# A change to a kernel

A Trainium2 kernel in Tile. Each change is traced through the code before it is run; then its result is given, and at the end why.

## The inputs

From the reference program:

~~~python
kernel_name = 'mk_gnn_preln_d1_gnn_r16_673c24'
~~~

The reference program's inputs, by name, type and shape:

~~~text
x: float32 [1024, 512]
src: int32 [16384]
dst: int32 [16384]
L0_gnn_cond: float32 [16, 256, 512]
L0_gnn_bn_w: float32 [512]
L0_gnn_bn_b: float32 [512]
L0_gnn_gcn_in_w: float32 [512, 512]
L0_gnn_gcn_in_b: float32 [512]
L0_gnn_gcn_out_w: float32 [512, 512]
L0_gnn_gcn_out_b: float32 [512]
L0_gnn_Wq: float32 [4, 512, 512]
L0_gnn_Wk: float32 [4, 512, 512]
L0_gnn_Wv: float32 [4, 512, 512]
L0_gnn_Wo: float32 [4, 512, 512]
L0_gnn_ln2_w: float32 [4, 512]
L0_gnn_ln2_b: float32 [4, 512]
L0_gnn_ln3_w: float32 [4, 512]
L0_gnn_ln3_b: float32 [4, 512]
L0_gnn_geglu_w: float32 [4, 512, 4096]
L0_gnn_geglu_b: float32 [4, 4096]
L0_gnn_ffo_w: float32 [4, 2048, 512]
L0_gnn_ffo_b: float32 [4, 512]
~~~

## The kernel

This version passes the check below. Parts that the changes do not touch are left out, as marked.

~~~python
from contextlib import ExitStack, contextmanager, nullcontext
import concourse.bass as bass
import concourse.tile as tile
from concourse import mybir
from concourse.masks import make_identity
from concourse._compat import with_exitstack
F32 = mybir.dt.float32
F16 = mybir.dt.float16
BF16 = mybir.dt.bfloat16
F32R = mybir.dt.float32r
I32 = mybir.dt.int32
AF = mybir.ActivationFunctionType
OP = mybir.AluOpType
AX = mybir.AxisListType
P = 128
EPS = 1e-5
RSQRT_SEED = float(0x5F3759DF)
TINY = 2.0 ** -12
INWARD = 1.0 - 2.0 ** -13
# ... lines 20 to 46 left out
):
    nc = tc.nc
    pin = tc.keep_in_program_order
    N, D = x.shape
    E = src.shape[0]
    BS, M, DC = cond.shape
    L = Wq.shape[0]
    DFF = ffo_w.shape[1]
    H = 8
    DH = D // H
    NB = N // P
    KC = D // P
    HP = H // 2
    ET = E // P
# ... lines 61 to 69 left out
    rows = ctx.enter_context(tc.tile_pool(name="rows", bufs=1))
    small = ctx.enter_context(tc.tile_pool(name="small", bufs=4))
    dram = ctx.enter_context(tc.tile_pool(name="dram", bufs=1, space=bass.MemoryType.DRAM))
    psum = ctx.enter_context(tc.tile_pool(name="psum", bufs=8, space=bass.MemoryType.PSUM))
    @contextmanager
    def waiting_for(ins, engine):
        traced = nc.cur_bb.bb.instructions
        n = len(traced)
        yield
        for i in traced[n:]:
            if i.engine == engine:
                tc.add_manual_dep(i, ins.ins.name, mybir.DependencyInfo(
                    mybir.DependencyClass.Sync, mybir.DependencyReason.DATA))
    @contextmanager
    def in_order(engine):
        traced = nc.cur_bb.bb.instructions
        n = len(traced)
        before = next((i for i in reversed(traced) if i.engine == engine), None)
        yield
        for i in traced[n:]:
            if i.engine == engine:
                if before is not None:
                    tc.add_manual_dep(i, before.name, mybir.DependencyInfo(
                        mybir.DependencyClass.NoSync, mybir.DependencyReason.DATA))
                before = i
    def bank(name):
        return psum.tile([P, 512], F32, tag="bank", name=name)
    def t512(name, dtype=F32):
        return work.tile([P, 512], dtype, tag="t512", name=name)
    def slot(name):
        return slots.tile([P, 2, 512], F32, tag="slot", name=name)
    def slots_of(n, name):
        return [slot(f"{name}_{i}") for i in range(n)]
# ... lines 103 to 123 left out
        rsqrt.first = nc.vector.tensor_scalar(v, var, float(eps), None, OP.add)
# ... lines 125 to 149 left out
    def scaled(xts, mv, rstd, name, to=None):
        xns = []
        for i, xt in enumerate(xts):
            xn = to[i] if to else t512(f"xn_{name}_{i}")
            scaled.last = nc.vector.tensor_scalar(xn, xt, mv[:, 2 * i:2 * i + 1],
                                                  rstd[:, i:i + 1], OP.subtract, OP.mult)
            xns.append(xn)
# ... lines 157 to 159 left out
    def transposed(t, name, each=lambda ins: ins):
        pt = bank(f"tr_{name}")
        for k in range(4):
            transposed.last = each(nc.tensor.transpose(pt[:, k * P:(k + 1) * P],
# ... lines 164 to 170 left out
    gcols = const.tile([P, L * 2 * DFF // P], F32, name="gcols")
    dinv = const.tile([P, NB], F32, name="dinv")
    x_mean = const.tile([P, 2, NB], F32, name="x_mean")
    x_root, x_shift = (const.tile([P, NB], F32, name=n) for n in ("x_root", "x_shift"))
    c_dram = dram.tile([NB, P, NB, P], F32, name="c_dram")
    dinv_dram = dram.tile([NB, P], F32, name="dinv_dram")
    left_dram = dram.tile([NB, P, N], F32, name="left_dram")
    LN2W, LN2B, LN3W, LN3B = (i * L * KC for i in range(4))
    BNW = 4 * L * KC
    BNB = BNW + KC
    hall = hpool.tile([P, NB, D], F32, name="hall")
# ... lines 182 to 188 stand in the diff
        t.tensor_tensor(t2, b22, t1, OP.subtract)
        return (t_last or t).tensor_tensor(t4, b21, t2, OP.subtract)
    def sums_of_a(t, a11, a12, a21, a22, s1, s2, s4):
        t.tensor_tensor(s1, a21, a22, OP.add)
        t.tensor_tensor(a21, a11, a21, OP.subtract)
        t.tensor_tensor(s2, s1, a11, OP.subtract)
        return t.tensor_tensor(s4, a12, s2, OP.subtract)
    def halves_of(t):
        return t.rearrange("p (a b) -> p a b", a=2)
    def turn_cond(g, by=(0, 1), each=lambda ins: ins):
        t = slots_of(2, f"ct_0_{g}")
        for i, ctile in enumerate(raw_conds.pop(g)):
            pt = four(transposed(ctile, f"cond_{g}_{i}", each))
            for k in range(2):
                to, of = t[k][:, :, i * P:(i + 1) * P], pt[:, 2 * k:2 * k + 2, :]
                if by[k]:
                    nc.vector.tensor_copy(to, of)
                else:
                    nc.scalar.copy(to, of)
# ... lines 208 to 220 left out
    def load_cond(l, g):
        if g < NG:
            raw_x[l, g] = slots_of(2, f"ct_{l}_{g}")
# ... lines 224 to 226 left out
    left = None
    def blocks_of_w(w):
        return [w[k][:, :, d * M:(d + 1) * M] for d in range(2) for k in range(2)]
    def multiply(to, left, right, cols_of, start, each=lambda ins: ins):
        for n, (l0, l1, r0, r1) in enumerate(cols_of):
            at = to if len(cols_of) == 1 else to[:, n * (r1 - r0):(n + 1) * (r1 - r0)]
            for k in range(2):
                each(nc.tensor.matmul(at, left[:, k, l0:l1], right[:, k, r0:r1],
                                      start=start and n == 0 and k == 0,
                                      stop=n == len(cols_of) - 1 and k == 1,
                                      skip_group_check=True))
    def twelve_bits(t):
        return t.bitcast(F32R)
    def left_parts(x, name, t=None):
        parts = [slots_of(len(x), f"{n}_{name}") for n in ("ah", "al", "as")]
# ... lines 242 to 251 left out
    def right_parts(x, name, room=None):
        parts = [slots_of(len(x), f"{n}_{name}") for n in ("bh", "bl", "bs")]
# ... lines 254 to 267 left out
    def split_cond(l, g):
        if g < NG:
            if l == 0:
                save_cond(g)
            conds[g] = left_parts(raw_x.pop((l, g)), f"c_{l}_{g}")
    conds = {}
    def plain(to, left, c, right, of=range(KC)):
# ... lines 275 to 277 left out
    class Twelve:
        def __init__(self, name, left, c, right, to, by):
            self.name, self.left, self.c, self.right = name, left, c, right
            self.to, self.by = to, by
        def multiply(self, which, start, stop):
            left, right = self.left[which], self.right[which]
            for k in range(KC):
                pin(nc.tensor.matmul(self.bank,
                                     twelve_bits(left[k // 2])[:, k % 2,
                                                               self.c * P:(self.c + 1) * P],
                                     twelve_bits(right[k // 2])[:, k % 2, :],
                                     start=start and k == 0, stop=stop and k == KC - 1,
                                     skip_group_check=True))
        def begin(self):
            self.bank = bank(self.name)
            self.multiply(0, True, False)
            self.multiply(1, False, True)
            nc.scalar.mul(self.bank, self.bank, 1.0 + TINY)
        def end(self):
            self.multiply(2, False, True)
            if self.by:
                nc.vector.tensor_copy(self.to(), self.bank)
            else:
                nc.scalar.copy(self.to(), self.bank)
    def staggered(units, beside):
        for i, u in enumerate(units):
            u.begin()
            if i:
                units[i - 1].end()
            if i in beside:
                beside[i]()
        units[-1].end()
    def blocks_in(kept, g, name):
        def block(c):
            def to():
                if g not in kept:
                    kept[g] = slots_of(2, name)
                return kept[g][c // 2][:, c % 2, :]
            return to
        return block
    def keys(l, g, wk, n=0, by=(0, 1)):
        to = blocks_in(kTs, g, f"kT_{l}_{g}")
        return [Twelve(f"k_{l}_{g}_{c}", wk, c, conds[g], to(c), by[c % 2]) for c in range(n, KC)]
    def values(l, g, wv, n=0, by=(0, 1)):
        to = blocks_in(vs, g, f"v_{l}_{g}")
# ... lines 323 to 326 left out
    gp = graph.enter_context(tc.tile_pool(name="graph", bufs=1))
# ... lines 328 to 332 left out
    for nb in range(NB):
# ... lines 334 to 361 left out
    first = gp.tile([P, 2], F32, name="first")
# ... lines 363 to 368 left out
    high = gp.tile([ET, P], F32, name="high")
# ... lines 370 to 401 left out
    (_, load_act, load_pe, load_dve, _), (unsorted,) = nc.values_load_multi_w_load_instructions(total_out, min_val=0,
                                                                   max_val=2 * P)
# ... lines 404 to 411 left out
    for nb, xn in enumerate(scaled(xb, mean, root, "x", xb)):
        with tc.issue_after(cond_turned.ins):
            pt = transposed(xn, f"x{nb}")
        c0 = (nb % 4) * P
# ... lines 416 to 441 left out
    def project_steps(nb, hT, w, name, emit):
        ph = bank(f"hw_{name}_{nb}")
        c0 = (nb % 4) * P
# ... lines 445 to 451 left out
        for _ in project_steps(*args):
# ... lines 453 to 471 left out
        degrees.last = nc.tensor.matmul(pdeg[:, d:d + 1], of_d, ones, start=True, stop=True,
                                        skip_group_check=True)
# ... lines 474 to 516 left out
    def count_any():
        pe = bank("edges_any")
        for i, of in enumerate((edges_f[:, 2, :], high)):
# ... lines 520 to 525 left out
        for quarter in range(4):
            of = [bank(f"ca_{quarter}_{s}") for s in range(4)]
            n0 = quarter * 2 * P
            for t in range(ET):
                low = low_hot(t, f"la_{quarter}_{t}")
                for s in range(NB):
# ... lines 532 to 535 left out
                    c0 = s % 2 * 2 * P
# ... lines 537 to 539 left out
            for q in range(2):
                d = 2 * quarter + q
                c0 = (d % 2 * 2 + q) * P
# ... lines 543 to 592 left out
        for _ in steps:
# ... lines 594 to 606 left out
    with waiting_for(rsqrt.first, mybir.EngineType.PE):
# ... lines 608 to 610 left out
    def aggregate(parts, name, emit):
        for ds in [(0, 1), *((d,) for d in range(2, NB))]:
# ... lines 613 to 619 left out
            for d, to in zip(ds, pa):
                emit(d, to)
    def aggregate_turned(pa, counts, parts, sources, half, stop):
        for k in range(KC):
            for s in sources:
                for i, part in enumerate(parts):
                    nc.tensor.matmul(pa[k], part[s][:, k * P:(k + 1) * P],
                                     counts[s][:, half * 512:(half + 1) * 512],
                                     start=s == 0 and i == 0,
                                     stop=stop and s == sources[-1] and i == 1,
                                     skip_group_check=True)
            yield k
    def add_left_turned(left, rows, pas):
        for d in range(NB):
            nc.sync.dma_start(left.rearrange("p a b -> p (a b)"), left_dram[d])
            c0 = d % 4 * P
            for k in range(KC):
                for part in rows:
                    for s in range(NB):
                        nc.tensor.matmul(pas[d // 4][k][:, c0:c0 + P],
                                         part[s][:, k * P:(k + 1) * P], by_sources(left)[:, s, :],
                                         start=False, stop=False, skip_group_check=True)
    graph.close()
    parts_pool = graph.enter_context(tc.tile_pool(name="parts", bufs=NB))
    high_rows = [parts_pool.tile([P, 512], F32, tag="high", name=f"high_{nb}") for nb in range(NB)]
    parts_in = of_twelve_bits(high_rows), of_twelve_bits(rows_of("hs_low"))
    for nb in range(NB):
        own, hi = hs_in[nb], high_rows[nb]
        if nb == NB - 1:
            nc.scalar.mul(own, own, root[:, nb:nb + 1])
            nc.scalar.copy(parts_in[0][nb], own)
            last_low = nc.gpsimd.tensor_tensor(parts_in[1][nb], own, hi, OP.subtract)
        else:
            nc.scalar.mul(parts_in[0][nb], own, root[:, nb:nb + 1])
            nc.vector.scalar_tensor_tensor(parts_in[1][nb], own, root[:, nb:nb + 1], hi,
                                           OP.mult, OP.subtract)
    nc.gpsimd.tensor_copy(dinv, root)
    def into_h(d, pa):
        nc.vector.scalar_tensor_tensor(h[d], pa, root[:, d:d + 1], h[d], OP.mult, OP.add)
    def acc_tile(name):
        return accs.tile([P, 512], F32, tag="acc", name=name)
    def turn(xn, to_halves, c0, wcol, bcol, name, by=(0, 1), each=lambda ins: ins):
        pt = transposed(xn, name, each)
        for k in range(KC):
            to = to_halves[k // 2][:, k % 2, c0:c0 + P]
            of = pt[:, k * P:(k + 1) * P]
            w, b = cols[:, wcol + k:wcol + k + 1], cols[:, bcol + k:bcol + k + 1]
            if by[k % 2]:
# ... lines 668 to 679 stand in the diff
        banks = [bank(f"sc_{l}_{g}_{u}") for u in range(4)]
        for c2 in range(2):
            for a in range(2):
                for j in range(2):
                    pj = slice(j * DH, (j + 1) * DH)
                    for b in range(2):
                        pin(nc.tensor.matmul(
                            banks[2 * c2 + j][b * NPG:(b + 1) * NPG, a * M:(a + 1) * M],
                            qT[g // 4][c2][pj, a, c0 + b * NPG:c0 + (b + 1) * NPG],
                            kT[c2][pj, a, b * M:(b + 1) * M], start=True, stop=True))
        for u in range(4):
# ... lines 691 to 701 left out
            for a in range(2):
                scores.last = nc.vector.tensor_scalar(pr3[:, a, :], pr3[:, a, :], inv[:, a:a + 1],
# ... lines 704 to 706 left out
    def mix(l, g, probs, v, hooks, each=pin):
        po = bank(f"po_{l}_{g}")
# ... lines 709 to 738 left out
        parts = high, low, third = [t512(f"o{n}_{l}_{g}") for n in "hls"]
        mix.last = nc.scalar.mul(twelve_bits(high), po, INWARD * TINY)
        def rest():
            nc.vector.scalar_tensor_tensor(twelve_bits(low), high, -1.0 / TINY, po, OP.mult, OP.add)
            mix.last = nc.vector.tensor_tensor(twelve_bits(third), high, low, OP.subtract)
            return parts
        return rest
    def attn_out(l, g, left, right, each=lambda ins: ins):
        y, x = bank(f"oy_{l}_{g}"), bank(f"ox_{l}_{g}")
        for which, to in enumerate((y, y, x)):
# ... lines 749 to 758 left out
    def out_parts(l, wo):
        high = four_wide(f"oh_{l}")
# ... lines 761 to 789 left out
    class Quad:
        def __init__(self, l, r, c, left, right, f):
            self.n, self.c, self.f = f"{l}_{r}_{c}", c, f
            self.cv = l * 2 * DFF // P + r * KC + c
            self.left, self.right = left, right
        def product(self, i, to, start, each=lambda ins: ins):
            multiply(to, self.left[i], self.right[i],
                     [(self.c * P, (self.c + 1) * P, 0, 512)], start, each)
        def first(self):
            self.a = bank(f"ga_{self.n}")
            self.product(0, self.a, True)
            if self.c % 2 == 0:
                Quad.room = slot(f"gs1_{self.n}")
            self.s1 = Quad.room[:, self.c % 2, :]
            nc.scalar.copy(self.s1, self.a)
        def second(self):
            self.product(1, self.a, False)
# ... lines 807 to 809 left out
        def rest(self, fill):
            n, bias = self.n, gcols[:, self.cv:self.cv + 1]
            b, c, d = (bank(f"{x}_{n}") for x in ("gb", "gc", "gd"))
            u2, u3 = (acc_tile(f"g{x}_{n}") for x in ("u2", "u3"))
            g0, g1 = (t512(f"{x}_{n}") for x in ("g0", "g1"))
            f0, f1 = self.f.of(self.c)
            def add(to, x, y):
                self.last = pin(nc.vector.tensor_tensor(to, x, y, OP.add))
            self.product(5, b, True, pin)
            add(u2, b, self.s1)
            fill()
            self.product(6, c, True, pin)
            add(u3, c, u2)
            fill()
            self.product(4, d, True, pin)
            add(g1, d, u3)
            self.gate(g1, n)
            fill()
            self.product(3, c, False, pin)
            add(g0, c, u2)
            self.gate(g0, n)
            fill()
            self.product(2, d, False, pin)
            add(d, d, u2)
            pin(nc.vector.scalar_tensor_tensor(f0, self.a, bias, g0, OP.add, OP.mult))
            pin(nc.vector.scalar_tensor_tensor(f1, d, bias, g1, OP.add, OP.mult))
            self.f.store(self.c)
            fill()
            fill()
# ... lines 839 to 867 left out
    class Chunk:
        def __init__(self, l, r, c):
            self.n, self.c = f"{l}_{r}_{c}", c
            self.cv = l * 2 * DFF // P + r * KC + c
            self.x = [flat(slot(f"gxa_{self.n}")), t512(f"gxb_{self.n}")]
            if c % 2 == 0:
                tag = ("row", "last")[c // 2]
                Chunk.room = rows.tile([P, D], F32, tag=tag, name=f"gy_{self.n}")
            self.last = columns_of(Chunk.room)[:, c % 2]
            for k, n in enumerate((2, 1)):
                for j in range(2):
                    c0 = j * DFF + r * D + c * P
                    of = geglu_w[l][2 * k * P:2 * (k + 1) * P, c0:c0 + P]
                    nc.sync.dma_start(columns_of(self.x[k])[:, n * j],
                                      of.rearrange("(k p) f -> p k f", p=P))
            self.parts = [None, None]
# ... lines 884 to 900 left out
        def part(self, i, which):
            n = SPLIT.index(i)
            return self.parts[n // 4][which][:, n % 4]
        def multiply(self, i, which, to, start, stop):
            for k in range(2):
                pin(nc.tensor.matmul(to, self.part(i, which)[:, k, :],
                                     self.rights[i][which].bitcast(F32R)[:, k, :],
                                     start=start and k == 0, stop=stop and k == 1,
                                     skip_group_check=True))
# ... lines 910 to 924 left out
        def gate(self, to, of):
            cg = self.cv + DFF // P
            pin(nc.scalar.activation(to, of, AF.Gelu, bias=gcols[:, cg:cg + 1]))
        def steps(self, sum_next):
            n, bias = self.n, gcols[:, self.cv:self.cv + 1]
            def add(to, x, y):
                pin(nc.vector.tensor_tensor(to, x, y, OP.add))
# ... lines 932 to 936 left out
            s1, u2, u3 = (acc_tile(f"g{x}_{n}") for x in ("s1", "u2", "u3"))
            pin(nc.scalar.copy(s1, self.end(0)))
            self.scale(6)
            yield
            add(u2, self.end(5), s1)
# ... lines 942 to 944 left out
            add(u3, self.end(6), u2)
            self.scale_onto(1, s1)
            g1 = acc_tile(f"g1_{n}")
            d = self.end(4)
            add(g1, d, u3)
            self.scale_onto(3, u3)
# ... lines 951 to 953 left out
            g0 = acc_tile(f"g0_{n}")
            self.gate(g0, self.end(3))
            self.gate(g1, g1)
            for k in range(2):
                pin(nc.tensor.matmul(d, self.last[:, k, :], self.rights[2][:, k, :], start=False,
# ... lines 959 to 961 left out
            add(d, d, u2)
            yield
            pin(nc.vector.scalar_tensor_tensor(f1, d, bias, g1, OP.add, OP.mult))
            self.f.store(self.c)
    class Gated:
        def __init__(self, l, r):
            self.n, self.r, self.tiles = f"{l}_{r}", r, []
        def of(self, c):
            if c == len(self.tiles):
                self.tiles.append(slot(f"fT_{self.n}_{c}"))
# ... lines 972 to 979 stand in the diff
    UNITS = DFF // (2 * P)
    class Output:
        def __init__(self, l):
            self.l, self.raw, self.f, self.raw_w, self.w, self.banks = l, {}, {}, {}, {}, {}
        def fetch(self, n):
# ... lines 985 to 992 stand in the diff
        def fetch_w(self, u):
            if u < UNITS:
                self.raw_w[u] = slot(f"wff_{self.l}_{u}")
                nc.sync.dma_start(self.raw_w[u], ffo_w[self.l][2 * u * P:2 * (u + 1) * P, :].rearrange(
                    "(k p) f -> p k f", p=P))
        def split_w(self, u):
            x, name = self.raw_w.pop(u), f"wff_{self.l}_{u}"
            h, l, s = self.w[u] = [slot(f"{n}_{name}") for n in ("bh", "bl", "bs")]
            nc.scalar.mul(twelve_bits(h), x, INWARD / TINY)
            yield
            for k in range(2):
                pin(nc.vector.scalar_tensor_tensor(
                    twelve_bits(l)[:, k, :], x[:, k, :], 1.0 / TINY, h[:, k, :], OP.mult,
                    OP.subtract))
                yield
                pin(nc.vector.scalar_tensor_tensor(
                    twelve_bits(s)[:, k, :], h[:, k, :], -TINY, l[:, k, :], OP.mult, OP.add))
# ... lines 1010 to 1013 left out
        def unit(self, n):
            s, u = divmod(n, UNITS)
            left, right = self.f.pop(n), self.w[u]
            for b in range(4):
                if u == 0:
                    self.banks[b] = [bank(f"{x}_{self.l}_{s}_{b}") for x in ("fy", "fx")]
                y, x = self.banks[b]
                for which, to in enumerate((y, y, x)):
                    for k in range(2):
                        pin(nc.tensor.matmul(
                            to, twelve_bits(left[which][0])[:, k, b * P:(b + 1) * P],
                            twelve_bits(right[which])[:, k, :],
# ... lines 1026 to 1084 stand in the diff
    def into_h_and_norm(d, pa):
        into_h(d, pa)
        moments_into(mv_first[d // 4][:, d % 4 * 2:d % 4 * 2 + 2], [h[d]], f"ln2_0_{d}")
        if d == 3:
            scale_first(0, deviations(mv_first[0], "ln2_0_0"))
    def scale_first(half, root):
        blocks = range(4 * half, 4 * half + 4)
        xns.update(zip(blocks, scaled([h[nb] for nb in blocks], mv_first[half], root,
                                      f"ln2_0_{4 * half}")))
        scale_first.last = scaled.last
    def scaled_by_act(blocks, mv, root, name):
        n = len(blocks)
        less = small.tile([P, 4], F32, tag="less", name=f"less_{name}", bufs=2)[:, :n]
        scaled_by_act.last = nc.vector.scalar_tensor_tensor(less, mv.rearrange("p (n c) -> p n c", c=2)[:, :, 0], -1.0,
                                       root, OP.mult, OP.mult)
        def scale(*which):
            for i in which or range(n):
                nb = blocks[i]
# ... lines 1103 to 1106 left out
    mv_ready, to_scale = {}, []
    def take_moments(l, blocks, start=0, stop=None):
        n, name = len(blocks), f"{l}_{blocks[0]}"
        stop = stop or n
        if not start:
            mv_ready[blocks[0]] = small.tile([P, 2 * n], F32, tag=f"mv{n}", name=f"mv_{name}", bufs=2)
        moments_into(mv_ready[blocks[0]][:, 2 * start:2 * stop], [h[nb] for nb in blocks[start:stop]],
                     f"ln2_{name}_{start}")
    def ready_first(l, blocks):
        mv, name = mv_ready.pop(blocks[0]), f"ln2_{l}_{blocks[0]}"
        to_scale.append(scaled_by_act(blocks, mv, deviations(mv, name), name))
    def turn_first(l, blocks, by=((0, 1),)):
        for i, nb in enumerate(blocks):
            xn, c0 = xns.pop(nb), nb % 4 * P
            turn(xn, lnT[nb // 4], c0, LN2W + l * KC, LN2B + l * KC, f"ln2_{l}_{nb}",
                 by[i % len(by)], pin)
    nc.vector.tensor_scalar(cols[:, :2 * L * KC], cols[:, :2 * L * KC], DH ** -0.5, None, OP.mult)
    lnT = [slots_of(2, f"ln2T_0_{i}") for i in range(2)]
    wk = right_parts(raw_wk, "wk_0")
    split_cond(0, 0)
    wv = right_parts(raw_wv, "wv_0")
# ... lines 1128 to 1131 left out
    def four_wide(name):
        return wos.tile([P, 4, 512], F32, tag="wos", name=name)
    def load_counts():
        again = [t.bitcast(F32R).rearrange("p a b -> p (a b)") for t in slots_of(NB, "ce")]
        for to, of in zip(again, c_dram):
            nc.gpsimd.dma_start(to, of.rearrange("p d n -> p (d n)"))
        nc.sync.dma_start(dinv_dram.rearrange("n p -> p n"), dinv)
        row = [t512(f"dinv_{half}") for half in range(2)]
        for half in range(2):
            of = dinv_dram[4 * half:4 * half + 4].rearrange("n p -> (n p)")
            nc.sync.dma_start(row[half], bass.AP(tensor=of.tensor, offset=of.offset,
                                                 ap=[[0, P], [1, 512]]))
        return again, row
    def load_base():
        pairs = slots_of(NB // 2, "base")
# ... lines 1147 to 1150 left out
    def into_parts(nb):
        for rows in hs_out:
            if nb not in rows:
                rows.take(nb)
        high, low = (rows[nb].bitcast(F32R) for rows in hs_out)
        nc.scalar.mul(high, h[nb], dinv[:, nb:nb + 1])
        nc.vector.scalar_tensor_tensor(low, h[nb], dinv[:, nb:nb + 1], hs_out[0][nb], OP.mult,
                                       OP.subtract)
    class RowsInTurn(dict):
        def __init__(self, name):
            self.name = name
        def take(self, nb):
            pair = slot(f"{self.name}_{nb // 2}")
            for i in range(2):
                self[nb // 2 * 2 + i] = pair[:, i, :]
    wq = load_w(Wq[0], "wq_0")
    with tc.issue_after(load_w.last.ins):
        for d in range(NB):
# ... lines 1169 to 1188 stand in the diff
                    take_moments(l, half[1], 0, 2)
# ... lines 1190 to 1225 stand in the diff
        else:
            turn_cond(2)
        ln3T, ln3S, right = [], [], []
        def take_ln3():
            ln3T.extend(slots_of(2, f"ln3T_{l}_{i}") for i in range(2))
            ln3S.extend(slots_of(3, f"ln3S_{l}"))
            right.extend([ln3T[0][0], ln3T[0][1], ln3T[1][1], ln3S[2], ln3S[0], ln3S[1],
                          ln3T[1][0]])
        def ln3_norm(*blocks, behind=None):
            with tc.issue_after(behind.ins) if behind else nullcontext():
                if blocks:
                    of = [h[nb] for nb in blocks]
                    name = f"ln3_{l}_{blocks[0]}"
                    xns.update(zip(blocks, scaled(of, *moments(of, name), name)))
        def ln3_turn(nb, by=(0, 1), each=lambda ins: ins):
            turn(xns.pop(nb), ln3T[nb // 4], nb % 4 * P, LN3W + l * KC, LN3B + l * KC,
                 f"ln3_{l}_{nb}", by, each)
        def ln3_sums(t, nb):
            c0 = nb % 4 * P
            of = [ln3T[i][k][:, :, c0:c0 + P] for k in range(2) for i in range(2)]
            return sums_of_b(t, *of, *(x[:, :, c0:c0 + P] for x in ln3S), nc.gpsimd)
# ... lines 1247 to 1251 left out
        def fetch_x(nb):
            if not fetched:
                fetched["bias"] = rows.tile([P, D], F32, tag="last", name=f"bias_out_{l}")
                load_row(gcn_out_b, 0, "bias_out", fetched["bias"])
            fetched[nb] = acc_tile(f"x_again_{nb}")
            nc.sync.dma_start(fetched[nb], x[nb * P:(nb + 1) * P, :])
        def base_of(nb):
            xt, bias_out, xn = fetched.pop(nb), fetched["bias"], acc_tile(f"again_{nb}")
# ... lines 1260 to 1265 left out
        def add_bias(t, *blocks):
            if not ffb:
                ffb.append(load_row(ffo_b, l * D, f"ffb_{l}"))
            for nb in blocks:
# ... lines 1270 to 1277 left out
        for g in range(NG - 1):
            if g == NG - 2:
                take_ln3()
                raw = load_geglu(l, 0)
# ... lines 1282 to 1284 left out
            if g == NG - 2:
                with waiting_for(scores.last, mybir.EngineType.Pool):
                    left = geglu_weights(l, 0, *raw)
# ... lines 1288 to 1347 left out
        f, quads = quads_of(l, 0, left, right)
        last = l == L - 1
        lnT = None
        Chunk.rights = {2: right[2]}
        def all_parts():
            for i in EARLY:
                x, name = right[i], f"{l}_{i}"
                if i == EARLY[-1]:
                    wide = four_wide(f"gr_{l}")
                    high, mid = wide[:, :2, :], wide[:, 2:, :]
                else:
                    high, mid = slot(f"gr_{name}"), slot(f"gr_{name}")
# ... lines 1360 to 1365 left out
        parts = all_parts()
# ... lines 1367 to 1408 left out
        def split_first():
            long, short = (ready[0].split_steps(low, nc.vector) for low in (False, True))
            next(long)
            next(short)
            return [parts] + [long] * 3 + [short] * 2
# ... lines 1414 to 1426 left out
        before = None
        for r in range(1, R):
            f = Gated(l, r)
            for c in range(KC):
# ... lines 1431 to 1437 left out
                chunk = ready.pop(0)
# ... lines 1439 to 1460 left out
                        load()
                before = flow
        next(ahead)
        output.fetch_w(2)
        output.fetch_w(3)
        for _ in range(3):
            next(before, None)
        def nothing():
            pass
        beside = {}
# ... lines 1471 to 1477 stand in the diff
                again, dinv_row = load_counts()
            def fetch_last():
                nonlocal w_out
# ... lines 1481 to 1487 stand in the diff
                raw_wk = load_w(Wk[l + 1], f"wk_{l + 1}")
                load_cond(l + 1, 0)
            def fetch_values():
                nonlocal raw_wv
                raw_wv = load_w(Wv[l + 1], f"wv_{l + 1}")
            def split_of(to, raw, name, i):
                for part, t in zip(to, right_parts(raw[i:i + 1], f"{name}_{l + 1}_{i}")):
                    part.extend(t)
            def norm_first():
                take_moments(l + 1, half[0], 2)
                ready_first(l + 1, half[0])
            def fetch_more():
                nonlocal wq
                wq = load_w(Wq[l + 1], f"wq_{l + 1}")
                load_cond(l + 1, 1)
            beside = {8: lambda: (fetch_next(), take_moments(l + 1, half[0], 0, 2)),
# ... lines 1504 to 1506 left out
                      12: lambda: split_cond(l + 1, 0),
                      13: fetch_more,
                      14: lambda: split_of(wv, raw_wv, "wv", 0)}
        with in_order(mybir.EngineType.DVE):
            for n in range(2 * UNITS):
                output.fetch(n + 2)
                output.split(n + 1)
                output.fetch_w(n + 4)
                for _ in range(5):
                    next(ahead, None)
                output.unit(n)
# ... lines 1518 to 1531 stand in the diff
        add_left_turned(slot("left_out"), hs_out, pas)
    (a11, a12), (a21, a22) = aT
    s1, s2, s3, s4 = slots_of(4, "as")
    def scale(half, k):
# ... lines 1536 to 1544 stand in the diff
        for i in range(2):
            sum_up(*sums, OP.subtract, i)
    class Rows:
        def __init__(self, p):
            self.p, self.at = p, slice(p * P, (p + 1) * P)
            self.x = bank(f"px_{p}")
            self.base = base[p], base[p + 4]
            self.w = acc_tile(f"pw_{p}")
        def product(self, i, to, start):
            left = (a11, a12, s4, a22, s1, s2, s3)[i]
            multiply(to, left[:, :, self.at], w_out[i], [(0, P, 0, M)], start)
        def add(self, row, at, of, engine=nc.vector):
            at = self.base[row][:, at]
            engine.tensor_tensor(at, of, at, OP.add)
# ... lines 1559 to 1561 left out
        def first(self):
            self.product(0, self.x[:, :M], True)
            nc.scalar.copy(self.w[:, :M], self.x[:, :M])
        def second(self):
            self.product(1, self.x[:, :M], False)
        def shared(self):
            self.y = bank(f"py_{self.p}")
            self.product(5, self.y[:, M:], True)
            u2 = self.w[:, M:]
            nc.vector.tensor_tensor(u2, self.y[:, M:], self.w[:, :M], OP.add)
            for row, j in ((1, 1), (1, 0), (0, 1)):
                self.add(row, slice(j * M, (j + 1) * M), u2, nc.gpsimd)
        def third(self):
            self.product(6, self.y[:, :M], False)
            self.add(1, slice(M, D), self.y[:, :M])
        def fourth(self):
            self.product(4, self.x[:, M:], False)
            self.add(1, slice(M, D), self.x[:, M:])
        def lower(self):
            self.product(3, self.y[:, :M], False)
            self.add(1, slice(0, M), self.y[:, :M])
            self.store(1)
        def upper(self):
            self.product(2, self.x[:, M:], False)
            self.add(0, slice(0, D), self.x)
            self.store(0)
    every = [Rows(p) for p in range(4)]
    for x in every:
        x.first()
# ... lines 1591 to 1627 left out
~~~

## The check

Each version is built for the chip and then run in the instruction-level simulator with its race detector on. The run must end, and the outputs must be finite and agree with the reference within bounds. A version can fail by a data race, a semaphore race, a deadlock, NaN or inf, wrong values, a read of memory that it has not written, or a refusal by the build. The simulator fills memory that was never written with NaN and refuses most reads of bytes that still belong to an earlier tile. Tile gives a tile its slot at its first write; tiles of one tag take their slots in the order in which the code first writes them, while other ready work may be reordered; a deadlock over slots is found when the kernel is built.

## Change 1, to the kernel above

~~~diff
--- before.py
+++ after.py
@@ -182,7 +182,7 @@
     h = [hall[:, nb, :] for nb in range(NB)]
     base_dram = dram.tile([NB, P, D], F32, name="base_dram")
     cond_dram = dram.tile([NG, P, 4 * 512], F32, name="cond_dram")
-    f_dram = dram.tile([2, DFF // P, P, 2, 256], F32, name="f_dram")
+    f_dram = dram.tile([2, DFF // P, P, 512], F32, name="f_dram")
     def sums_of_b(t, b11, b12, b21, b22, t1, t2, t4, t_last=None):
         t.tensor_tensor(t1, b12, b11, OP.subtract)
         t.tensor_tensor(b12, b22, b12, OP.subtract)
@@ -668,12 +668,6 @@
                 nc.vector.tensor_scalar(to, of, w, b, OP.mult, OP.add)
             else:
                 nc.scalar.activation(to, of, AF.Identity, bias=b, scale=w)
-    def weight_sums(w, name):
-        s = slots_of(2, name)
-        blk = blocks_of_w(w)
-        s1, s2, s4 = (halves_of(s[i // 2][:, i % 2, :]) for i in range(3))
-        weight_sums.last = sums_of_a(nc.gpsimd, *blk, s1, s2, s4)
-        return [blk[0], blk[1], s4, blk[3], s1, s2, blk[2]]
     def scores(l, g, qT, kT):
         c0 = (g % 4) * P
         probs = {}
@@ -972,8 +966,7 @@
             return [self.tiles[c][:, i, :] for i in range(2)]
         def store(self, c):
             for s in range(2):
-                nc.sync.dma_start(f_dram[s, self.r * KC + c],
-                                  self.tiles[c][:, :, s * M:(s + 1) * M])
+                nc.sync.dma_start(f_dram[s, self.r * KC + c], self.tiles[c][:, s, :])
     def quads_of(l, r, left, right):
         f = Gated(l, r)
         return f, [Quad(l, r, c, left, right, f) for c in range(KC)]
@@ -985,8 +978,7 @@
             if n < 2 * UNITS:
                 s, u = divmod(n, UNITS)
                 self.raw[n] = slot(f"fr_{self.l}_{n}")
-                nc.sync.dma_start(self.raw[n], f_dram[s, 2 * u:2 * u + 2].rearrange(
-                    "c p i n -> p c (i n)"))
+                nc.sync.dma_start(self.raw[n], f_dram[s, 2 * u:2 * u + 2].rearrange("c p n -> p c n"))
         def split(self, n):
             if n in self.raw:
                 self.f[n] = left_parts([self.raw.pop(n)], f"f_{self.l}_{n}", nc.vector)
@@ -1026,59 +1018,44 @@
                             start=u == 0 and which != 1 and k == 0,
                             stop=u == UNITS - 1 and which != 0 and k == 1, skip_group_check=True))
                 if u == UNITS - 1:
-                    to = h[4 * (b // 2) + 2 * s + b % 2]
+                    to = h[4 * s + b]
                     nc.vector.scalar_tensor_tensor(to, y, 1.0 + TINY, to, OP.mult, OP.add)
                     nc.vector.tensor_tensor(to, x, to, OP.add)
-    def blocks_of_q(qT, c):
-        return [[qT[n][d][:, c, :] for n in range(2)] for d in range(2)]
-    class QueryQuad:
-        def __init__(self, l, c, left, right, qT):
-            self.n, self.c, self.left, self.right = f"{l}_{c}", c, left, right
-            self.to = blocks_of_q(qT, c)
-        def product(self, i, to, start):
-            multiply(to, self.left[i], self.right[i],
-                     [(self.c * P, (self.c + 1) * P, 0, 512)], start)
-        def first(self):
-            self.a = bank(f"qa_{self.n}")
-            self.product(0, self.a, True)
-            self.s1 = acc_tile(f"qs1_{self.n}")
-            nc.scalar.copy(self.s1, self.a)
-        def second(self):
-            self.product(1, self.a, False)
-            nc.scalar.copy(self.to[0][0], self.a)
-        def rest(self):
-            def add(to, of, term):
-                nc.vector.tensor_tensor(to, of, term, OP.add)
-            b, c, d = (bank(f"{x}_{self.n}") for x in ("qb", "qc", "qd"))
-            u2, u3 = (acc_tile(f"{x}_{self.n}") for x in ("qu2", "qu3"))
-            self.product(5, b, True)
-            add(u2, b, self.s1)
-            self.product(6, c, True)
-            add(u3, c, u2)
-            self.product(4, d, True)
-            add(self.to[1][1], d, u3)
-            self.product(3, c, False)
-            add(self.to[1][0], c, u2)
-            self.product(2, d, False)
-            add(self.to[0][1], d, u2)
-    def queries(l, wq):
-        qT = [slots_of(2, f"qT_{l}_{i}") for i in range(2)]
-        right = [lnT[0][0], lnT[0][1], lnT[1][1], lnS[2], lnS[0], lnS[1], lnT[1][0]]
-        quads = [QueryQuad(l, c, wq, right, qT) for c in range(2)]
-        for q in quads:
-            q.first()
-        for q in quads:
-            q.second()
-        for q in quads:
-            q.rest()
-        return qT
-    def ln_sums(l):
-        wide = four_wide(f"ln2S_{l}")
-        return [wide[:, :2, :], wide[:, 2:, :], slot(f"ln2S_{l}")]
-    def sum_first(t, nb):
-        c0 = nb % 4 * P
-        of = [lnT[i][k][:, :, c0:c0 + P] for k in range(2) for i in range(2)]
-        return sums_of_b(t, *of, *(x[:, :, c0:c0 + P] for x in lnS))
+    class Rows:
+        def __init__(self, l, half, x):
+            self.x, self.n, self.parts = x, f"ln2_{l}_{half}", [[], [], []]
+        def high(self, i):
+            for n, part in zip("hls", self.parts):
+                part.append(slot(f"b{n}_{self.n}_{i}"))
+            nc.scalar.mul(twelve_bits(self.parts[0][i]), self.x[i], INWARD / TINY)
+        def rest(self, i):
+            (h, l, s), x = (t[i] for t in self.parts), self.x[i]
+            for k in range(2):
+                nc.vector.scalar_tensor_tensor(twelve_bits(l)[:, k, :], x[:, k, :], 1.0 / TINY,
+                                               h[:, k, :], OP.mult, OP.subtract)
+            for k in range(2):
+                Rows.last = nc.vector.scalar_tensor_tensor(
+                    twelve_bits(s)[:, k, :], h[:, k, :], -TINY, l[:, k, :], OP.mult, OP.add)
+    class QueryWeights:
+        def __init__(self, l, x):
+            high = four_wide(f"ah_wq_{l}")
+            self.x, self.l = x, l
+            self.parts = [[high[:, :2, :], high[:, 2:, :]], [], []]
+        def high(self, i):
+            for n, part in zip("ls", self.parts[1:]):
+                part.append(slot(f"a{n}_wq_{self.l}_{i}"))
+            nc.scalar.mul(twelve_bits(self.parts[0][i]), self.x[i], INWARD * TINY)
+        def rest(self, i):
+            (h, l, s), x = (t[i] for t in self.parts), self.x[i]
+            nc.vector.scalar_tensor_tensor(twelve_bits(l), h, -1.0 / TINY, x, OP.mult, OP.add)
+            for k in range(2):
+                nc.gpsimd.tensor_tensor(twelve_bits(s)[:, k, :], h[:, k, :], l[:, k, :],
+                                        OP.subtract)
+    def queries(l, half, wq, rows, by):
+        to = blocks_in(qTs, half, f"qT_{l}_{half}")
+        return [Twelve(f"q_{l}_{half}_{c}", wq.parts, c, rows.parts, to(c), by[c % 2])
+                for c in range(KC)]
+    qTs = {}
     xns = {}
     mv_first = [small.tile([P, 2 * 4], F32, tag="mv_first", name=f"mv_first_{i}", bufs=2)
                 for i in range(2)]
@@ -1169,20 +1146,21 @@
             nc.sync.dma_start(c_dram[:, :, d, :].rearrange("s p n -> p s n"), by_sources(C[d]))
     again = dinv_row = w_out = raw_wv = None
     for l in range(L):
-        lnS = []
+        wq = QueryWeights(l, wq)
+        first_rows, more_rows = None, None
         if l:
             units = keys(l, 0, wk, by=(0, 0)) + values(l, 0, wv, by=(0, 0))
             units[0].to()
-            with waiting_for(right_parts.last, mybir.EngineType.Pool):
-                wq = weight_sums(wq, f"wqs_{l}")
         else:
             scale_first(1, deviations(mv_first[1], "ln2_0_4"))
-            with waiting_for(scale_first.last, mybir.EngineType.Pool):
-                wq = weight_sums(wq, "wqs_0")
+            for i in range(2):
+                wq.high(i)
+                with waiting_for(scale_first.last, mybir.EngineType.Pool):
+                    wq.rest(i)
             kTs[0], vs[0], kTs[1] = (begun[n] for n in ("k0", "v0", "k1"))
             units = keys(0, 0, wk, 2) + values(0, 0, wv, 1)
         def turn_some():
-            nonlocal lnT
+            nonlocal lnT, first_rows
             if l:
                 lnT = [slots_of(2, f"ln2T_{l}_{i}") for i in range(2)]
                 with in_order(mybir.EngineType.DVE):
@@ -1190,36 +1168,49 @@
                     turn_first(l, half[0], ((1, 1), (0, 0)))
                     take_moments(l, half[1], 2)
                     ready_first(l, half[1])
-                    lnS.extend(ln_sums(l))
-                    sum_first(nc.vector, 0)
-                    sum_first(nc.vector, 1)
             else:
                 turn_first(0, range(4))
-                lnS.extend(ln_sums(0))
-        def turn_more():
-            to_scale[0](2, 3)
+            first_rows = Rows(l, 0, lnT[0])
+        def split_first(i):
+            first_rows.high(i)
             with in_order(mybir.EngineType.DVE):
-                turn_first(l, half[1][:2], ((1, 1),))
+                first_rows.rest(i)
+        def turn_more(*blocks):
+            with in_order(mybir.EngineType.DVE) if l else nullcontext():
+                turn_first(l, blocks, ((1, 1), (0, 0)))
+        def split_more(i):
+            nonlocal more_rows
+            if not i:
+                more_rows = Rows(l, 1, lnT[1])
+            more_rows.high(i)
+            with in_order(mybir.EngineType.DVE):
+                more_rows.rest(i)
+        def split_wq(i):
+            wq.high(i)
+            with in_order(mybir.EngineType.DVE):
+                wq.rest(i)
+        def staggered_queries(half, rows, beside):
+            staggered(queries(l, half, wq, rows, (1, 0)), beside)
         if l:
             with in_order(mybir.EngineType.Activation):
                 first = to_scale.pop()
-                staggered(units, {1: lambda: first(0, 1), 2: lambda: first(2, 3), 4: turn_some,
-                                  6: lambda: to_scale[0](0, 1), 7: turn_more})
+                staggered(units, {0: lambda: split_wq(0), 1: lambda: first(0, 1),
+                                  2: lambda: first(2, 3), 3: lambda: split_wq(1), 4: turn_some,
+                                  5: lambda: split_first(0), 6: lambda: split_first(1),
+                                  7: lambda: to_scale[0](0, 1)})
+                staggered_queries(0, first_rows, {
+                    0: lambda: (to_scale[0](2, 3), turn_more(*half[1][:2])),
+                    1: lambda: turn_more(*half[1][2:]),
+                    2: lambda: split_more(0), 3: lambda: split_more(1)})
                 to_scale.clear()
-                with in_order(mybir.EngineType.DVE):
-                    turn_first(l, half[1][2:], ((0, 0), (1, 1)))
-                    sum_first(nc.vector, 2)
-                    sum_first(nc.vector, 3)
-                    split_cond(l, 1)
         else:
-            staggered(units, {2: turn_some, len(units) - 1: lambda: turn_first(0, range(4, 8))})
-            sum_first(nc.gpsimd, 0)
-            sum_first(nc.gpsimd, 1)
+            staggered(units, {2: turn_some, 3: lambda: split_first(0), 4: lambda: split_first(1)})
             fetch_cond(2)
-            sum_first(nc.vector, 2)
-            sum_first(nc.vector, 3)
-            split_cond(l, 1)
-        qT = queries(l, wq)
+            staggered_queries(0, first_rows, {0: lambda: turn_more(*range(4, 8)),
+                                              2: lambda: split_more(0), 3: lambda: split_more(1)})
+        split_cond(l, 1)
+        staggered_queries(1, more_rows, {})
+        qT = [qTs.pop(i) for i in range(2)]
         wo = load_w(Wo[l], f"wo_{l}")
         if l:
             load_cond(l, 2)
@@ -1471,7 +1462,7 @@
         if last:
             hs_out.extend(RowsInTurn(f"hs_{n}_out") for n in ("high", "low"))
             def begin_last():
-                for nb in (0, 1, 4, 5):
+                for nb in range(4):
                     into_parts(nb)
             def fetch_counts():
                 nonlocal again, dinv_row
@@ -1481,7 +1472,7 @@
                 w_out = out_weights(nc.gpsimd, L, 0, load_w(gcn_out_w, "w_out"))
             beside = {8: begin_last, 9: fetch_counts, 13: fetch_last}
         else:
-            half = [0, 1, 4, 5], [2, 3, 6, 7]
+            half = range(4), range(4, 8)
             wk, wv = [[], [], []], [[], [], []]
             def fetch_next():
                 nonlocal raw_wk
@@ -1518,14 +1509,14 @@
                 beside.get(n, nothing)()
             if not last:
                 split_of(wv, raw_wv, "wv", 1)
-    for nb in (6, 7, 2, 3):
+    for nb in range(4, 8):
         into_parts(nb)
     parts_out = [{nb: of.bitcast(F32R) for nb, of in rows.items()} for rows in hs_out]
     base = load_base()
     pas = []
     for half in range(2):
         pas.append([bank(f"agg_out_{half}_{k}") for k in range(KC)])
-        for _ in aggregate_turned(pas[half], again, parts_out, (0, 1, 4, 5), half, False):
+        for _ in aggregate_turned(pas[half], again, parts_out, range(4), half, False):
             pass
     aT = [slots_of(2, f"aT_{half}") for half in range(2)]
     with tc.If(unsorted > 0):
@@ -1536,9 +1527,9 @@
         nc.vector.tensor_tensor(aT[half][k // 2][:, k % 2, :], pas[half][k], dinv_row[half], OP.mult)
     def sum_up(to, x, y, op, i):
         nc.vector.tensor_tensor(to[:, i, :], x[:, i, :], y[:, i, :], op)
-    for k in aggregate_turned(pas[0], again, parts_out, (6, 7, 2, 3), 0, True):
+    for k in aggregate_turned(pas[0], again, parts_out, range(4, 8), 0, True):
         scale(0, k)
-    for k in aggregate_turned(pas[1], again, parts_out, (6, 7, 2, 3), 1, True):
+    for k in aggregate_turned(pas[1], again, parts_out, range(4, 8), 1, True):
         scale(1, k)
         sum_up(*((s3, a11, a21, OP.subtract) if k < 2 else (s1, a21, a22, OP.add)), k % 2)
     for sums in (s2, s1, a11), (s4, a12, s2):
~~~

### Trace

1. The diff, hunk by hunk.
- `f_dram` goes from `[2, DFF // P, P, 2, 256]` to `[2, DFF // P, P, 512]`, the same bytes.
- `weight_sums` goes (two slots, Pool work in place).
- `Gated.store` and `Output.fetch` change indices.
- `unit` writes `h[4 * s + b]`.
- `QueryQuad`, `ln_sums` and `sum_first` go. `Rows`, `QueryWeights` and a `Twelve`-based `queries` come, with tags `slot`, `wos` and `bank`.
- The layer head is rescheduled around `staggered`.
- Block orders (0,1,4,5)/(2,3,6,7) become 0..3/4..7 in the norms, `into_parts` and the aggregation.

2. Does the DRAM round trip still deliver the right nodes? `right` begins `ln3T[0][0], ln3T[0][1]`, so products 0 and 1 build `self.a` from node half 0. It goes to `f0`, which is `tiles[c][:, 0, :]`, and `f1` is half 1. `store` now sends `tiles[c][:, s, :]`, `[P, 512]`, into `f_dram[s, r*KC+c]`, also `[P, 512]`. `fetch` reads `[2, P, 512]` as `p c n` into a `[P, 2, 512]` slot. For n=0: s=0, u=0, chunks 0 and 1. The beside keys run to 14, consistent with UNITS = 8; n=15 then gives s=1, u=7, chunks 14 and 15. Stationary column `b * P` of half s is block 4s+b, as `to = h[4 * s + b]` says. Store, fetch and destination agree.

3. Are the h blocks ready when their readers come? With s=0 the last unit is n=7, which finishes h[0..3]. `beside` runs after `output.unit(n)`, so entry 8 (`begin_last`, or `take_moments(l + 1, half[0], 0, 2)`) comes later and reads blocks 0..3. Blocks 4..7 finish at n=15. `into_parts(4..7)` follows the loop, and `take_moments(l, half[1], 0, 2)` lies in the next layer. `range` slices and `blocks[0]` give keys 0 and 4 in `mv_ready`. Tile tracks the data through `h[nb]`.

4. Do the output aggregation's flags survive? `aggregate_turned(..., range(4), half, False)` begins at s=0, i=0, so `start` fires once per bank. With `range(4, 8)`, `sources[-1]` is 7 and `stop` fires at s=7, i=1. The Trainium skill's PSUM page says that a first matmul clears the bits of the whole bank on the quadrants it writes, and later ones add where the bits are set. Each `pas[half][k]` is its own bank, so no other group clears it. `RowsInTurn.take` makes pairs 0 and 1 first, then 2 and 3: the same number of slots. `add_left_turned` reads all eight rows after `into_parts(4..7)`.

5. Is the three-product arithmetic right with the sides exchanged? Let T = TINY. Left parts: h = T·ah, l = al (`h * (-1/TINY) + x`), s = T·ah − al (`h - l`). Right parts: h = bh/T, l = bl/T, s = −bh + bl/T. Then h·h + l·l = ah·bh + al·bl/T. Times (1+T) this is ah·bh + T·ah·bh + al·bl/T + al·bl. Adding s·s = ah·bl − T·ah·bh − al·bl/T + al·bh leaves (ah+al)(bh+bl). `begin` multiplies which=0 and 1 before `nc.scalar.mul(..., 1.0 + TINY)`, and `end` adds which=2 without `start`. The quadrant bits remain set, since ScalarE writes do not alter them.

6. Shapes and indices of the query product. `wq.parts[0]` is two `[P, 2, 512]` views of one wide tile, and l and s are slots of that shape. `left[k // 2][:, k % 2, c*P:(c+1)*P]` is `[P, 128]`. The right part `[:, k % 2, :]` is `[P, 512]`, and the bank `[P, 512]`. `turn` puts feature chunk k at `to_halves[k // 2][:, k % 2]`, the same index. `blocks_in` writes output chunk c at `qTs[half][c // 2][:, c % 2, :]`; `scores` reads `qT[g // 4][c2][pj, a, ...]`, and old `blocks_of_q` used `qT[n][d][:, c, :]`. These match. Every part that PE reads as F32R is written through `twelve_bits`.

7. Operand legality. `Rows.rest` and `QueryWeights.rest` use `scalar_tensor_tensor` on SBUF tiles with immediates. Pool's `tensor_tensor` reads h and l, both SBUF, so the rule that GpSimd cannot touch PSUM is kept. `end` copies PSUM to SBUF on DVE or ACT. All operands start at partition 0.

8. Names. `class Rows` exists twice in one function, the second after the layer loop. `turn_some` calls `Rows(l, 0, lnT[0])` inside the loop, when the name is the first class, and `every` uses the second. `split_first` is also defined twice per layer. The lambdas `split_first(0)` run inside `staggered`, before the later `def split_first():`, and the next layer redefines the one-argument form first. `wq` becomes a `QueryWeights` at the top, and `fetch_more` later rebinds it to a loaded list. Whether unseen lines still name `lnS` or `weight_sums.last` cannot be read here.

9. Is every part written before its read? Layer 0: `wq.high/rest(0,1)` come first. `units` has 2+3=5 entries; at 2 blocks 0..3 are turned, at 3 and 4 `first_rows` is split, and then half 0 is multiplied. Blocks 4..7 turn at query 0, after `scale_first(1, ...)`; `split_more` runs at 2 and 3, before `staggered_queries(1, ...)`. Later layers, 8 units: `split_wq` at 0 and 3, `first(0,1)` and `first(2,3)` before `turn_some` at 4, splits at 5 and 6, `to_scale[0](0, 1)` at 7, `to_scale[0](2, 3)` at query 0 with blocks 4 and 5, blocks 6 and 7 at query 1. `first` was popped, so `to_scale[0]` is half 1. No part is missing.

10. Could slots or banks lock? The pool size is left out, so the old and new demands are compared roughly. Old, layer l>0 near unit 4: wk 6, wv 6, conds 6, kT 2, v 2, wq and sums 4, lnT 4, lnS 1, next raw cond 2: 33. New at unit 4: the same with 4 slots of wq l/s (the raw pair is released) and no lnS: 32. At unit 5 the split of `first_rows` adds 3 slots, and at unit 6 it adds 3 more, less lnT[0]'s released tiles. In query 0 group 0's conds are released before `split_more`'s six. The `wos` tile takes the place of `ln2S` in the same cycle, before `oh` and `gr`. A `staggered` chain keeps two banks, plus one for a transpose. In-order chains on ACT and DVE follow code order, as PE's pins do, and each unit's inputs precede it. No backward edge appears.

11. Does moving `split_cond(l, 1)` out of the in-order block hurt? Its data come from an earlier load, its slots are requested after `more_rows`, and Tile orders its writes. The dropped `waiting_for(right_parts.last, Pool)` only ordered Pool's removed sums.

12. Weighing: layout, arithmetic and readiness all close. The riskiest new access is the read of `first_rows.parts` by the half-0 queries, closed by `split_first` at two entries before the queries. The remaining doubt is slot pressure with an unseen pool size and unseen uses of removed names. The forecast is that the version passes.

Verdict before the run: it passes the check (chance of passing: 82 in 100).

### Result

The version passed the check. It also gave the right result on a Trainium2 chip.

## Why change 1 passed

A near version read memory that it had not written, or went out of bounds:

~~~text
RuntimeError: Attempt to read data for sbuf tensor ln2T_1_0_0_20380 (id: 5813) accessed memory that's potentially conflicting with
  - wv_1_0_20119 (line 100, id: 5773)
~~~

From that version to this one (the hunks that bear on the fault; 4 others are left out):

~~~diff
--- before.py
+++ after.py
@@ -183,5 +183,5 @@
     base_dram = dram.tile([NB, P, D], F32, name="base_dram")
     cond_dram = dram.tile([NG, P, 4 * 512], F32, name="cond_dram")
-    f_dram = dram.tile([2, DFF // P, P, 2, 256], F32, name="f_dram")
+    f_dram = dram.tile([2, DFF // P, P, 512], F32, name="f_dram")
     def sums_of_b(t, b11, b12, b21, b22, t1, t2, t4, t_last=None):
         t.tensor_tensor(t1, b12, b11, OP.subtract)
@@ -967,6 +967,5 @@
         def store(self, c):
             for s in range(2):
-                nc.sync.dma_start(f_dram[s, self.r * KC + c],
-                                  self.tiles[c][:, :, s * M:(s + 1) * M])
+                nc.sync.dma_start(f_dram[s, self.r * KC + c], self.tiles[c][:, s, :])
     def quads_of(l, r, left, right):
         f = Gated(l, r)
@@ -980,6 +979,5 @@
                 s, u = divmod(n, UNITS)
                 self.raw[n] = slot(f"fr_{self.l}_{n}")
-                nc.sync.dma_start(self.raw[n], f_dram[s, 2 * u:2 * u + 2].rearrange(
-                    "c p i n -> p c (i n)"))
+                nc.sync.dma_start(self.raw[n], f_dram[s, 2 * u:2 * u + 2].rearrange("c p n -> p c n"))
         def split(self, n):
             if n in self.raw:
@@ -1021,5 +1019,5 @@
                             stop=u == UNITS - 1 and which != 0 and k == 1, skip_group_check=True))
                 if u == UNITS - 1:
-                    to = h[4 * (b // 2) + 2 * s + b % 2]
+                    to = h[4 * s + b]
                     nc.vector.scalar_tensor_tensor(to, y, 1.0 + TINY, to, OP.mult, OP.add)
                     nc.vector.tensor_tensor(to, x, to, OP.add)
@@ -1475,5 +1473,5 @@
             beside = {8: begin_last, 9: fetch_counts, 13: fetch_last}
         else:
-            half = [0, 1, 4, 5], [2, 3, 6, 7]
+            half = range(4), range(4, 8)
             wk, wv = [[], [], []], [[], [], []]
             def fetch_next():
~~~

From layer 1 on, `turn_some` turns only `half[0]`, and `Rows(l, 0, lnT[0])` is split in the next two entries, 5 and 6: `high(0)` reads all 512 columns of `lnT[0][0]`. `turn` fills 128 columns per block, in `lnT[nb // 4]` at `nb % 4 * P`, so all four blocks 0..3 must be turned first. `half = range(4), range(4, 8)` keeps this right.

The near version has the same query code but `half = [0, 1, 4, 5], [2, 3, 6, 7]`. Blocks 0 and 1 fill columns 0..255 of `lnT[0]`; 4 and 5 go to `lnT[1]`. Columns 256..511 still hold the slot's former tile. The message names both: the read of `ln2T_1_0_0` (layer 1, half 0, first slot) meets bytes of `wv_1_0`. The deciding rule, that bytes of an earlier tile may not be read, is the checker's, seen in the message.

The order also needs blocks 0..3 finished before their moments are taken: entry 8 takes blocks 0 and 1, and `norm_first`, whose entry is not printed, takes 2 and 3. `to = h[4 * s + b]`, with the matching `store` and `fetch`, gives that: s=0 ends at n=7. Changing `half` alone would take moments of blocks 2 and 3 too early (not run). Layer 0 was safe in both versions, by `turn_first(0, range(4))`.

The trace in hindsight. Steps 3 and 9 decided it: blocks 0..3 are finished by n=7, and turning precedes the splits. Step 3 errs in one detail: of the two forms of entry 8 only `begin_last` reads blocks 0..3, while `take_moments(l + 1, half[0], 0, 2)` reads 0 and 1. Step 9's "No part is missing" was checked by entry number; for later layers it never lists the columns of `lnT[0]` that `half[0]` fills, which is the very point where the near version broke.

Step 10's count at unit 4 is false. `staggered` calls `units[i - 1].end()` before `beside[i]`. Its "v 2" at unit 4 is false: the first values unit ends in trip 5, so v holds 0 slots then. So is the "lnT 4" that it carries over to the new version: `half[0]` fills only `lnT[0]`, and `lnT[1]` takes its two slots at query 0.

Step 10 rested on an unseen pool size and step 8 on unseen names; the pass settles both for the check.

To carry over. When a consumer that needed part of a buffer is changed to read a whole half of it, check that the blocks produced before it cover every column of that half, in later layers as well as the first, and that the earlier stage finishes those same blocks in time.
